# A change to a kernel

A Trainium2 kernel in raw Bass. Each change is traced through the code before it is run; then its result is given, and at the end why.

## The inputs

The reference program's inputs, by name, type and shape:

~~~text
x: float32 [64, 256, 256]
ctx_1024: float32 [64, 120, 256]
mask_Bx1xS2_bk0: bool [64, 1, 120]
L0_xattn_W_out: float32 [256, 256]
L0_xattn_scale: float32 []
L0_xattn_log_C: float32 []
L0_ffn_cn_w1: float32 [256, 256]
L0_ffn_cn_b1: float32 [256]
L0_ffn_cn_w2: float32 [256, 128]
L0_ffn_cn_b2: float32 [128]
L0_ffn_cn_w3: float32 [128, 64]
L0_ffn_cn_b3: float32 [64]
L0_ffn_cn_w4: float32 [64, 1]
L0_ffn_cn_b4: float32 [1]
L0_ffn_gc_w1: float32 [256, 128]
L0_ffn_gc_b1: float32 [128]
L0_ffn_gc_w2: float32 [128, 64]
L0_ffn_gc_b2: float32 [64]
L0_ffn_gc_w3: float32 [64, 1]
L0_ffn_gc_b3: float32 [1]
L0_ffn_adaptive_range: float32 [1]
~~~

## The kernel

This version passes the check below. Parts that the changes do not touch are left out, as marked.

~~~python
from contextlib import ExitStack
import concourse.bass as bass
from concourse import mybir
ALU = mybir.AluOpType
ACT = mybir.ActivationFunctionType
AX = mybir.AxisListType
F32 = mybir.dt.float32
F16 = mybir.dt.float16
U8 = mybir.dt.uint8
P = 128
EPS = 1e-5
MASKED = -1e30
EXP_ROOM = 64.0
Q_SCALE = 256.0
K_SCALE = 256.0
# ... lines 16 to 18 left out
        self.eng, self.seen = eng, {}
# ... lines 20 to 23 left out
def xattn_ffn_kernel(nc, x, ctx, mask, W_out, scale, log_C,
                     cn_w1, cn_b1, cn_w2, cn_b2, cn_w3, cn_b3, cn_w4, cn_b4,
                     gc_w1, gc_b1, gc_w2, gc_b2, gc_w3, gc_b3, adaptive_range, out):
    NB, S, E = x.shape
    KEYS = ctx.shape[1]
    H, DH = 16, 16
    TT = S // P
    EK = E // P
# ... lines 32 to 34 left out
    SLOT = 2 * DH
    M2, M3 = cn_w2.shape[1], cn_w3.shape[1]
    G1, G2 = gc_w1.shape[1], gc_w2.shape[1]
    GROUP = 8
    CB = 4
    CT = CB * S
    HALF = CT // 2
    CYCLES = 3
    LAG = 3
    XR = 16
    NLOAD = 4
    BANK = 512
    NGROUPS = NB // GROUP
    with ExitStack() as stack:
# ... lines 49 to 55 left out
        wo_in = sb("wo_in", [P, EK, E])
        wo_t = sb("wo_t", [P, EK, E])
        w1 = sb("w1", [P, EK, E])
        w2 = sb("w2", [P, EK, M2])
        w3 = sb("w3", [P, M3])
        w4col = sb("w4col", [P, 1])
        w4rep = sb("w4rep", [P, 2, P])
        g1 = sb("g1", [P, EK, G1])
# ... lines 64 to 66 left out
        b1 = sb("b1", [P, EK])
        b2 = sb("b2", [P, 1])
        b3 = sb("b3", [P, 1])
# ... lines 70 to 72 left out
        half_b4 = sb("half_b4", [P, 1])
# ... lines 74 to 76 left out
        cs_tok = sb("cs_tok", [P, 1])
# ... lines 78 to 82 left out
        mask_u8 = sb("mask_u8", [NB, KEYS], U8)
        mask_f = sb("mask_f", [NB, KEYS])
        exp_bias = sb("exp_bias", [KEYS, NB])
        xy = sb("xy", [P, XR, TT * E])
        cbuf = sb("cbuf", [KEYS, NLOAD, E])
        va = sb("va", [KEYS, 3, H, SLOT])
        stats1 = sb("stats1", [P, TT, 6])
        mv1 = sb("mv1", [P, 2, TT, 2])
        rstd1 = sb("rstd1", [P, 2, TT])
        var1 = sb("var1", [P, TT])
        var2 = sb("var2", [P, TT])
        minus_half = sb("minus_half", [P, TT])
        q_hat = sb("q_hat", [P, TT, E])
        q_hl = sb("q_hl", [P, 2, TT, PAIRS, 2, 2, 2 * DH], F16)
        k_max = sb("k_max", [KEYS, 1])
        k_amax = sb("k_amax", [KEYS, 1])
        k_inv = sb("k_inv", [KEYS, 1])
        t_scale = sb("t_scale", [KEYS, 4, 1])
        k_hat = sb("k_hat", [KEYS, E])
        kz = sb("kz", [KEYS, 2, H, 2, 2, 2 * DH], F16)
        q_st = sb("q_st", [P, 2, PAIRS, S], F16)
        k_st = sb("k_st", [P, 2, H, KEYS], F16)
        probs = sb("probs", [KEYS, 2, H, S])
        o_t = sb("o_t", [P, 2, NG, S])
        inv_sum = sb("inv_sum", [P, TT, H])
        o_tok = sb("o_tok", [P, TT, E])
        of_t = sb("of_t", [P, EK, S])
        stats2 = sb("stats2", [P, TT, 6])
        mv2 = sb("mv2", [P, TT, 2])
        rstd2 = sb("rstd2", [P, TT])
        f_hat = sb("f_hat", [P, TT, E])
        f_t = sb("f_t", [P, EK, GROUP * S])
        f_sum = sb("f_sum", [P, EK, GROUP])
        h1 = sb("h1", [P, 2, EK, CT])
        h2 = sb("h2", [P, 2, CT])
        h3 = sb("h3", [P, 2, HALF])
        coup = sb("coup", [P, 2, CT])
        move = sb("move", [P, EK, CT])
        gh1 = sb("gh1", [P, GROUP])
        gh2 = sb("gh2", [P, GROUP])
        gth = sb("gth", [P, GROUP])
        cs_batch = sb("cs_batch", [P, GROUP])
        ps = stack.enter_context(nc.psum_tensor("ps", [P, 8, BANK], F32))
        ps_flat = ps[:].rearrange("p b n -> p (b n)")
        SCORE_BANKS = ((0, 1), (2, 3))
# ... lines 128 to 133 stand in the diff
        s_mask = sem("s_mask")
        s_ldx = [sem(f"s_ldx{n}") for n in range(NLOAD)]
        s_ldc = [sem(f"s_ldc{n}") for n in range(NLOAD)]
        s_st = [sem(f"s_st{n}") for n in range(XR)]
        s_pool0, s_vec0, s_act0, s_pe0 = sem("s_pool0"), sem("s_vec0"), sem("s_act0"), sem("s_pe0")
        s_va = sem("s_va")
        s_stats = sem("s_stats")
        s_mv = sem("s_mv")
        s_var, s_var2 = sem("s_var"), sem("s_var2")
        s_rstd = sem("s_rstd")
        s_qhat = sem("s_qhat")
        s_qhi = sem("s_qhi")
        s_qlo = sem("s_qlo")
        s_qhl, s_kz = sem("s_qhl"), sem("s_kz")
        s_kmax, s_kamax, s_kinv = sem("s_kmax"), sem("s_kamax"), sem("s_kinv")
        s_tsc = sem("s_tsc")
        s_khat, s_khi, s_klo = sem("s_khat"), sem("s_khi"), sem("s_klo")
# ... lines 151 to 164 left out
        s_stats2, s_mv2, s_rstd2, s_fhat = sem("s_stats2"), sem("s_mv2"), sem("s_rstd2"), sem("s_fhat")
        s_ftr = sem("s_ftr")
        s_ft = sem("s_ft")
        s_l1 = sem("s_l1")
        s_h1 = sem("s_h1")
        s_l2 = sem("s_l2")
        s_h2 = sem("s_h2")
        s_l3, s_h3 = sem("s_l3"), sem("s_h3")
        s_l4, s_th = sem("s_l4"), sem("s_th")
        s_coup = sem("s_coup")
        s_move = sem("s_move")
        s_upd = sem("s_upd")
# ... lines 177 to 183 left out
        weight_loads = [
            (wo_in[:], W_out.rearrange("(k p) f -> p k f", p=P)),
            (w1[:], cn_w1.rearrange("(k p) f -> p k f", p=P)),
            (w2[:], cn_w2.rearrange("(k p) f -> p k f", p=P)),
            (w3[:], cn_w3),
            (w4col[0:M3, :], cn_w4), (w4col[M3:P, :], cn_w4),
# ... lines 190 to 192 left out
            (b1[:, 0:1], col(cn_b1[0:P])), (b1[:, 1:2], col(cn_b1[P:E])),
            (b2[:], col(cn_b2)),
            (b3[0:M3, :], col(cn_b3)), (b3[M3:P, :], col(cn_b3)),
# ... lines 196 to 198 left out
        for n, one in enumerate((scale, log_C, cn_b4, gc_b3, adaptive_range)):
            weight_loads.append((scal[:, n:n + 1], one.partition_broadcast(P)))
        n_weights = 16 * len(weight_loads)
        def slots():
            for i in range(-2, NB + LAG + 1):
                yield "attention", i
                done = i - LAG
                if done >= 0 and (done + 1) % GROUP == 0:
                    yield "ffn", done // GROUP
        def passes(g):
            n = g * CYCLES * 2
            for cyc in range(CYCLES):
                yield cyc, n + 2 * cyc, n + 2 * cyc + 1
        @block.sync
        def _(eng):
            wait = Waits(eng)
            eng.dma_start(mask_u8[:], mask.rearrange("b a k -> b (a k)")).then_inc(s_mask, 16)
            def load(b):
                if b >= XR:
                    wait(s_st[b % XR], 16 * (b // XR))
                if b >= NLOAD:
                    wait(s_stats, 2 * (b - NLOAD + 1))
                eng.dma_start(xy[:, b % XR, :], x[b].rearrange("(p t) e -> p (t e)", t=TT)) \
                   .then_inc(s_ldx[b % NLOAD], 16)
                if b >= NLOAD:
                    wait(s_khat, b - NLOAD + 1)
                    wait(s_va, b - NLOAD + 1)
                eng.dma_start(cbuf[:, b % NLOAD, :], ctx[b]).then_inc(s_ldc[b % NLOAD], 16)
            for kind, i in slots():
                if kind == "attention":
# ... lines 229 to 234 left out
                    elif 0 <= i + 4 < NB and i >= -1:
                        load(i + 4)
                else:
                    for b in range(i * GROUP, (i + 1) * GROUP):
                        wait(s_res, b + 1)
                        eng.dma_start(out[b].rearrange("(p t) e -> p (t e)", t=TT), xy[:, b % XR, :]) \
                           .then_inc(s_st[b % XR], 16)
            for n in range(XR):
                eng.wait_ge(s_st[n], 16 * (NB // XR))
        @block.gpsimd
        def _(eng):
# ... lines 246 to 256 left out
            eng.memset(minus_half[:], -0.5).then_inc(s_pool0, 1)
            wait(s_pool0, 8)
            def prepare(b):
                wait(s_mv, 2 * (b + 1))
                if b >= 2:
                    wait(s_qhat, 2 * (b - 1))
                wait(s_rstd, b)
                eng.tensor_scalar(var1[:], mv1[:, b % 2, :, 1], EPS, None, ALU.add).then_inc(s_var, 1)
                wait(s_var, b + 1)
                eng.tensor_tensor(rstd1[:, b % 2, :], var1[:], minus_half[:], ALU.pow).then_inc(s_rstd, 1)
                wait(s_ldc[b % NLOAD], 16 * (b // NLOAD + 1))
                if b >= 3:
# ... lines 269 to 286 stand in the diff
            wait(s_pool0, 8)
            eng.tensor_copy(ident16[:], ident[:]).then_inc(s_vec0, 1)
            wait(s_mask, 16)
            eng.tensor_copy(mask_f[:], mask_u8[:]).then_inc(s_vec0, 1)
            def constants():
                wait(s_w, n_weights)
                eng.memset(w4rep[:], 0.0).then_inc(s_vec0, 1)
                eng.tensor_scalar(half_b4[:], scal[:, 2:3], 0.5, None, ALU.mult).then_inc(s_vec0, 1)
                eng.tensor_scalar(half_gb3[:], scal[:, 3:4], 0.5, None, ALU.mult).then_inc(s_vec0, 1)
                eng.tensor_scalar(sign_ar[:], scal[:, 4:5], sign[:, 0:1], None, ALU.mult).then_inc(s_vec0, 1)
                eng.tensor_scalar(cs_base[:], sign[:], 0.1, None, ALU.mult).then_inc(s_vec0, 1)
                eng.tensor_scalar(u_scale[:], scal[:, 0:1], 1.0 / (Q_SCALE * K_SCALE * DH ** 0.5), None, ALU.mult) \
                   .then_inc(s_vec0, 1)
                eng.tensor_scalar(g3rep[0:G2, :], ones[0:G2, :], g3col[0:G2, 0:1], None, ALU.mult).then_inc(s_vec0, 1)
                wait(s_vec0, 9)
                eng.tensor_scalar(w4rep[0:M3, 0, :], ones[0:M3, :], w4col[0:M3, 0:1], None, ALU.mult).then_inc(s_vec0, 1)
                eng.tensor_scalar(w4rep[M3:P, 1, :], ones[M3:P, :], w4col[M3:P, 0:1], None, ALU.mult).then_inc(s_vec0, 1)
                eng.tensor_scalar(cs_tok[:], sign_ar[:], 0.3, None, ALU.mult).then_inc(s_vec0, 1)
                eng.tensor_scalar(cs_glob[:], sign_ar[:], 0.7, None, ALU.mult).then_inc(s_vec0, 1)
                wait(s_act0, 1)
                eng.tensor_scalar(shift[:], clip[:], -EXP_ROOM, 0.0, ALU.add, ALU.max).then_inc(s_vec0, 1)
                wait(s_pe0, 2)
                eng.tensor_copy(wo_t[:].rearrange("p k e -> p (k e)"), banks(X_BANK)).then_inc(s_vec0, 1)
                wait(s_vec0, 15)
                eng.tensor_scalar(exp_bias[:], banks(TR_BANK)[0:KEYS, 0:NB], MASKED, shift[0:KEYS, 0:1],
                                  ALU.mult, ALU.subtract).then_inc(s_vec0, 1)
            def stats(b):
                wait(s_ldx[b % NLOAD], 16 * (b // NLOAD + 1))
                for t in range(TT):
                    wait(s_mv, 2 * b)
                    eng.bn_stats(stats1[:, t, :], xy[:, b % XR, t * E:(t + 1) * E]).then_inc(s_stats, 1)
                if b >= 2:
                    wait(s_rstd, b - 1)
                    wait(s_qhat, 2 * (b - 1))
                for t in range(TT):
                    wait(s_stats, 2 * b + t + 1)
                    eng.bn_aggr(mv1[:, b % 2, t, :], stats1[:, t, :]).then_inc(s_mv, 1)
            def key_max(b):
                wait(s_ldc[b % NLOAD], 16 * (b // NLOAD + 1))
                wait(s_kamax, b)
                eng.tensor_reduce(k_max[:], cbuf[:, b % NLOAD, :], AX.X, ALU.max, apply_absolute_value=True) \
                   .then_inc(s_kmax, 1)
            def key_scale(b):
                wait(s_kmax, b + 1)
                wait(s_tsc, b)
                eng.tensor_scalar(k_amax[:], k_max[:], TINY, None, ALU.max).then_inc(s_kamax, 1)
            def key_inverse(b):
                wait(s_kamax, b + 1)
                wait(s_khat, b)
                eng.reciprocal(k_inv[:], k_amax[:]).then_inc(s_kinv, 1)
                if b >= 4:
# ... lines 338 to 348 stand in the diff
                return bass.AP(z.tensor, z.offset, [list(z.ap[0]), [2 * HEAD, PAIRS], [HEAD + DH, 2], [1, DH]])
            def key_high(b):
                wait(s_khat, b + 1)
                if b >= 2:
                    wait(s_ktr, 2 * (b - 1))
                eng.tensor_copy(kz_heads(b, 0), k_hat[:].rearrange("k (p j d) -> k p j d", j=2, d=DH)) \
                   .then_inc(s_khi, 1)
            def key_low(b):
                wait(s_khi, b + 1)
                eng.tensor_tensor(kz_heads(b, 1), k_hat[:].rearrange("k (p j d) -> k p j d", j=2, d=DH),
                                  kz_heads(b, 0), ALU.subtract).then_inc(s_klo, 1)
# ... lines 360 to 372 stand in the diff
            def query_high(b):
                wait(s_qhat, 2 * (b + 1))
                if b >= 2:
                    wait(s_qtr, 2 * (b - 1))
                eng.tensor_scalar(q_part(b, 0), q_pairs, Q_SCALE, None, ALU.mult).then_inc(s_qhi, 1)
            def query_low(b):
                wait(s_qhi, b + 1)
                eng.scalar_tensor_tensor(q_part(b, 1), q_pairs, Q_SCALE, q_part(b, 0),
                                         ALU.mult, ALU.subtract).then_inc(s_qlo, 1)
            def query_twice(b):
                wait(s_qlo, b + 1)
                both = q_hl[:, b % 2].rearrange("p t a r h d -> p (t a) r (h d)")
                eng.tensor_copy(both[:, :, 1, :], both[:, :, 0, :]).then_inc(s_qhl, 1)
            def q_stack(b, t):
# ... lines 387 to 389 left out
                eng.tensor_copy(q_st[:, b % 2, :, t * P:(t + 1) * P],
                                banks(TR_BANK).bitcast(F16).rearrange("p (a q) -> p a q", q=P)).then_inc(s_qst, 1)
            def k_stack(b, n):
                wait(s_ktr, 2 * b + n + 1)
                if b >= 2:
                    wait(s_score, NG * (b - 1))
                eng.tensor_copy(k_st[:, b % 2, n * PAIRS:(n + 1) * PAIRS, :],
                                banks(TR_BANK).bitcast(F16)[:, 0:PAIRS * KEYS].rearrange("p (a q) -> p a q", q=KEYS)) \
                   .then_inc(s_kst, 1)
            def divide(b):
                for t in range(TT):
                    heads = banks(PV_BANKS[t]).rearrange("p (h s) -> p h s", s=SLOT)
# ... lines 402 to 404 left out
                for t in range(TT):
                    heads = banks(PV_BANKS[t]).rearrange("p (h s) -> p h s", s=SLOT)
                    wait(s_inv, 2 * b + t + 1)
                    wait(s_oftr, b)
                    eng.tensor_tensor(o_tok[:, t, :].rearrange("p (h d) -> p h d", d=DH), heads[:, :, 0:DH],
                                      inv_sum[:, t, :].unsqueeze(2).to_broadcast([P, H, DH]), ALU.mult) \
                       .then_inc(s_otok, 1)
            def attn_features(b):
                wait(s_oftr, b + 1)
                wait(s_proj, b)
                eng.tensor_copy(of_t[:].rearrange("p k q -> p (k q)"), banks(X_BANK)).then_inc(s_oft, 1)
            def residual(b):
                wait(s_proj, b + 1)
                eng.tensor_tensor(xy[:, b % XR, :], xy[:, b % XR, :], banks(X_BANK), ALU.add).then_inc(s_y, 1)
            def stats_2(b):
                wait(s_y, b + 1)
                wait(s_mv2, 2 * b)
                for t in range(TT):
                    eng.bn_stats(stats2[:, t, :], xy[:, b % XR, t * E:(t + 1) * E]).then_inc(s_stats2, 1)
                wait(s_rstd2, b)
                wait(s_fhat, 2 * b)
# ... lines 426 to 454 stand in the diff
                   .then_inc(s_res, 1)
# ... lines 456 to 494 stand in the diff
                        query_low(new)
# ... lines 496 to 503 stand in the diff
                            wait(s_gact, 3 * (i + 1))
                            eng.tensor_scalar(cs_batch[:], gth[:], cs_glob[:, 0:1], cs_base[:, 0:1],
                                              ALU.mult, ALU.add).then_inc(s_gcs, 1)
                            wait(s_gcs, i + 1)
                        update(i, 0, na)
                        update(i, 1, nb)
                    for b in range(i * GROUP, i * GROUP + CB):
                        results(b)
                    late = list(range(i * GROUP + CB, (i + 1) * GROUP))
# ... lines 513 to 515 left out
        def _(eng):
# ... lines 517 to 519 left out
            def tanh(b, n):
                wait(s_score, NG * b + n + 1)
                wait(s_tsc, b + 1)
                if b >= 2:
                    wait(s_pv, 2 * (b - 2) + n // 2 + 1)
                first = SCORE_BANKS[n % 2][0]
                eng.activation(probs[:, b % 2, n * HG:(n + 1) * HG, :].rearrange("k h q -> k (h q)"),
                               banks(first, 2)[0:KEYS, :], ACT.Tanh, scale=t_scale[:, b % 4, :]).then_inc(s_tanh, 1)
            def exp(b, n):
                wait(s_tanh, NG * b + 2 * n + 2)
                p = probs[:, b % 2, 2 * n * HG:2 * (n + 1) * HG, :].rearrange("k h q -> k (h q)")
                eng.activation(p, p, ACT.Exp, scale=clip[0:KEYS, 0:1], bias=exp_bias[:, b:b + 1]).then_inc(s_exp, 1)
            def attn_out(b, n):
                wait(s_pv, 2 * b + n + 1)
                if b >= 2:
                    wait(s_otr, 2 * (b - 1))
                eng.activation(o_t[:, b % 2, 2 * n:2 * n + 2, :].rearrange("p c q -> p (c q)"),
                               banks(PV_BANKS[n]), ACT.Copy).then_inc(s_ot, 1)
            def features(b):
                wait(s_ftr, b + 1)
                if b >= GROUP:
                    g = b // GROUP
                    wait(s_back, g * GROUP)
                    wait(s_glob, 3 * g)
                at = b % GROUP
                for k in range(EK):
# ... lines 546 to 555 stand in the diff
                wait(s_l2, 2 * n + half + 1)
                if n >= 2:
                    wait(s_l3, n - 1)
                eng.activation(h2[:, chunk, half * HALF:(half + 1) * HALF], banks(PV_BANKS[half]), ACT.Gelu,
                               bias=b2[:, 0:1]).then_inc(s_h2, 1)
# ... lines 561 to 588 stand in the diff
                        gelu1(na, 0)
                        if cyc == 0:
                            wait(s_glob, 3 * i + 1)
                            eng.activation(gh1[:], glob[:, 0:GROUP], ACT.Gelu, bias=gb1[:, 0:1], scale=1.0 / S) \
                               .then_inc(s_gact, 1)
                        gelu1(nb, 1)
                        if cyc == 0:
                            wait(s_glob, 3 * i + 2)
                            eng.activation(gh2[0:G2, :], glob[0:G2, GROUP:2 * GROUP], ACT.Gelu, bias=gb2[0:G2, 0:1]) \
                               .then_inc(s_gact, 1)
                        gelu2(na, 0, 0)
                        gelu2(na, 0, 1)
                        if cyc == 0:
                            wait(s_glob, 3 * i + 3)
                            if i:
# ... lines 604 to 615 stand in the diff
            reader = {}
            def claim(*which):
                for bank in which:
                    if bank in reader:
                        wait(*reader[bank])
            def read_by(s, n, *which):
                for bank in which:
                    reader[bank] = (s, n)
            wait(s_pool0, 4)
            wait(s_w, n_weights)
            for k in range(EK):
                for m in range(EK):
                    last = eng.transpose(banks(X_BANK)[:, k * E + m * P:k * E + (m + 1) * P],
                                         wo_in[:, m, k * P:(k + 1) * P], ident[:])
            last.then_inc(s_pe0, 1)
            wait(s_vec0, 2)
            eng.transpose(banks(TR_BANK)[0:KEYS, 0:NB], mask_f[:], ident[0:NB, 0:NB]).then_inc(s_pe0, 1)
            read_by(s_vec0, 16, X_BANK, TR_BANK)
            def query_stack(b, t):
                wait(s_qhl, b + 1)
                claim(TR_BANK)
                dst = banks(TR_BANK).bitcast(F16)
                for pair in range(PAIRS):
                    last = eng.transpose(dst[:, pair * P:(pair + 1) * P],
                                         q_hl[:, b % 2, t, pair].rearrange("p r h d -> p (r h d)"), ident16[:])
                last.then_inc(s_qtr, 1)
                read_by(s_qst, 2 * b + t + 1, TR_BANK)
            def key_stack(b, n):
                wait(s_kz, b + 1)
                claim(TR_BANK)
                dst = banks(TR_BANK).bitcast(F16)
                for j in range(PAIRS):
                    last = eng.transpose(dst[:, j * KEYS:(j + 1) * KEYS],
                                         kz[:, b % 2, n * PAIRS + j].rearrange("k h r d -> k (h r d)"),
                                         ident16[0:KEYS, 0:KEYS])
                last.then_inc(s_ktr, 1)
                read_by(s_kst, 2 * b + n + 1, TR_BANK)
            def scores(b, n):
                wait(s_qst, 2 * (b + 1))
                wait(s_kst, 2 * b + n // 2 + 1)
                pair_of_banks = SCORE_BANKS[n % 2]
                claim(*pair_of_banks)
                for j in range(HG):
                    h = n * HG + j
                    last = eng.matmul(banks(pair_of_banks[0], 2)[0:KEYS, j * S:(j + 1) * S],
                                      k_st[:, b % 2, h, :], q_st[:, b % 2, h // 2, :], start=True, stop=True)
                last.then_inc(s_score, 1)
                read_by(s_tanh, NG * b + n + 1, *pair_of_banks)
            def weighted_values(b, n):
                wait(s_exp, 2 * b + n + 1)
                wait(s_va, b + 1)
                claim(PV_BANKS[n])
                for c in (2 * n, 2 * n + 1):
                    for j in range(HG):
                        h = c * HG + j
                        last = eng.matmul(banks(PV_BANKS[n])[j * SLOT:(j + 1) * SLOT, (c % 2) * S:(c % 2 + 1) * S],
                                          va[:, b % 3, h, :], probs[:, b % 2, h, :], start=True, stop=True,
                                          tile_position=(0, j * SLOT))
                last.then_inc(s_pv, 1)
                read_by(s_ot, 2 * b + n + 1, PV_BANKS[n])
            def attn_to_tokens(b):
                wait(s_ot, 2 * (b + 1))
                for t in range(TT):
                    claim(PV_BANKS[t])
                    for c in range(NG):
                        last = eng.transpose(banks(PV_BANKS[t])[:, c * P:(c + 1) * P],
                                             o_t[:, b % 2, c, t * P:(t + 1) * P], ident[:])
                    last.then_inc(s_otr, 1)
                    read_by(s_otok, 2 * b + t + 1, PV_BANKS[t])
            def attn_to_features(b):
                wait(s_otok, 2 * (b + 1))
                claim(X_BANK)
                for k in range(EK):
                    for t in range(TT):
                        last = eng.transpose(banks(X_BANK)[:, k * S + t * P:k * S + (t + 1) * P],
                                             o_tok[:, t, k * P:(k + 1) * P], ident[:])
                last.then_inc(s_oftr, 1)
                read_by(s_oft, b + 1, X_BANK)
            def project(b):
                wait(s_oft, b + 1)
                claim(X_BANK)
                for t in range(TT):
                    for k in range(EK):
                        last = eng.matmul(banks(X_BANK)[:, t * E:(t + 1) * E], of_t[:, k, t * P:(t + 1) * P],
                                          wo_t[:, k, :], start=(k == 0), stop=(k == EK - 1))
                last.then_inc(s_proj, 1)
                read_by(s_y, b + 1, X_BANK)
            def norm_to_features(b):
                wait(s_fhat, 2 * (b + 1))
                claim(X_BANK)
                for k in range(EK):
                    for t in range(TT):
                        last = eng.transpose(banks(X_BANK)[:, k * S + t * P:k * S + (t + 1) * P],
                                             f_hat[:, t, k * P:(k + 1) * P], ident[:])
# ... lines 710 to 729 stand in the diff
                for k in range(EK):
                    last = eng.matmul(banks(PV_BANKS[half]), w2[:, k, :], h1[:, chunk, k, half * HALF:(half + 1) * HALF],
                                      start=(k == 0), stop=(k == EK - 1))
                last.then_inc(s_l2, 1)
# ... lines 734 to 753 stand in the diff
                    wait(s_ft, 2 * (g + 1) * GROUP)
                    claim(TR_BANK)
                    for k in range(EK):
                        last = eng.matmul(dst[:, 0:GROUP], g1[:, k, :], f_sum[:, k, :], start=(k == 0), stop=(k == EK - 1))
                else:
                    wait(s_gact, 3 * g + layer)
                    if layer == 1:
                        last = eng.matmul(dst[0:G2, GROUP:2 * GROUP], g2[:], gh1[:], start=True, stop=True)
                    else:
                        last = eng.matmul(dst[:, 2 * GROUP:3 * GROUP], g3rep[0:G2, :], gh2[0:G2, :],
                                          start=True, stop=True)
# ... lines 765 to 771 stand in the diff
                    for k in range(EK):
                        last = eng.transpose(banks(bank)[:, t * E + k * P:t * E + (k + 1) * P],
                                             f_t[:, k, at * S + t * P:at * S + (t + 1) * P], ident[:])
                last.then_inc(s_back, 1)
                read_by(s_res, b + 1, bank)
            late = []
            for kind, i in slots():
                if kind == "attention":
                    nxt, done, old = i + 1, i - 1, i - 2
# ... lines 781 to 786 stand in the diff
                    if ahead:
# ... lines 788 to 815 stand in the diff
                        if cyc == 0:
                            global_net(i, 0)
                        layer1(i, nb, 1)
                        if cyc == 0:
                            global_net(i, 1)
                        layer2(na, 0, 0)
# ... lines 822 to 831 stand in the diff
                    for b in range(first, first + CB):
                        to_tokens(b, na)
                    late = [(b, nb) for b in range(first + CB, first + GROUP)]
            for b, n in late:
                to_tokens(b, n)
_INS = ['x', 'ctx_1024', 'mask_Bx1xS2_bk0', 'L0_xattn_W_out', 'L0_xattn_scale', 'L0_xattn_log_C',
# ... lines 838 to 857 left out
~~~

## The check

Each version is built for the chip and then run in the instruction-level simulator with its race detector on. The run must end, and the outputs must be finite and agree with the reference within bounds. A version can fail by a data race, a semaphore race, a deadlock, NaN or inf, wrong values, a read of memory that it has not written, or a refusal by the build. The simulator fills memory that was never written with NaN and refuses most reads of bytes that still belong to an earlier tile. The race detector takes semaphore waits and drains, with what follows from them, as order. Queue order serves between TensorE's matmuls and transposes, except in the row-tile case below; on another engine it does not order a compute instruction's write after an earlier compute instruction's read, whatever the distance. It also counts as data races, when nothing orders them, two engines on one PSUM bank and 32-partition quadrant, reads included; two matmuls from different row tiles of one tiling mode into one bank and quadrant; and two Pool instructions in which different Q7 cores both read or both write the same 16 partitions, the cores being counted from each operand's start partition. A wait on an engine's compute instruction covers its earlier compute instructions. Most reads of SBUF or PSUM bytes last written under another tensor's name are refused, padding included.

## Change 1, to the kernel above

~~~diff
--- before.py
+++ after.py
@@ -128,6 +128,8 @@
         PV_BANKS = (4, 5)
         TR_BANK = 6
         X_BANK = 7
+        L3_BANKS = (6, 5)
+        L4_BANKS = (6, 4)
         def banks(first, n=1):
             return ps_flat[:, first * BANK:(first + n) * BANK]
         s_w = sem("s_w")
@@ -269,18 +271,38 @@
                     wait(s_pv, 2 * (b - 2))
                 eng.tensor_scalar(va[:, b % 3, :, 0:DH], cbuf[:, b % NLOAD, :].rearrange("k (h d) -> k h d", d=DH),
                                   1.0, None, ALU.mult).then_inc(s_va, 1)
+            def query_hat(b):
+                wait(s_rstd, b + 1)
+                wait(s_qlo, b)
+                for t in range(TT):
+                    eng.tensor_scalar(q_hat[:, t, :], xy[:, b % XR, t * E:(t + 1) * E],
+                                      mv1[:, b % 2, t, 0:1], rstd1[:, b % 2, t:t + 1],
+                                      ALU.subtract, ALU.mult).then_inc(s_qhat, 1)
+            def key_hat(b):
+                wait(s_kinv, b + 1)
+                wait(s_klo, b)
+                eng.tensor_scalar(k_hat[:], cbuf[:, b % NLOAD, :], k_inv[:, 0:1], K_SCALE, ALU.mult, ALU.mult) \
+                   .then_inc(s_khat, 1)
+            def norm_2(b):
+                wait(s_mv2, 2 * (b + 1))
+                wait(s_fhat, 2 * b)
+                eng.tensor_scalar(var2[:], mv2[:, :, 1], EPS, None, ALU.add).then_inc(s_var2, 1)
+                wait(s_var2, b + 1)
+                eng.tensor_tensor(rstd2[:], var2[:], minus_half[:], ALU.pow).then_inc(s_rstd2, 1)
+                wait(s_rstd2, b + 1)
+                wait(s_ftr, b)
+                for t in range(TT):
+                    eng.tensor_scalar(f_hat[:, t, :], xy[:, b % XR, t * E:(t + 1) * E],
+                                      mv2[:, t, 0:1], rstd2[:, t:t + 1], ALU.subtract, ALU.mult).then_inc(s_fhat, 1)
             for kind, i in slots():
                 if kind != "attention":
                     continue
+                if 0 <= i - LAG < NB:
+                    norm_2(i - LAG)
                 if i + 2 < NB:
                     prepare(i + 2)
-                if 0 <= i - 2 < NB:
-                    b = i - 2
-                    wait(s_mv2, 2 * (b + 1))
-                    wait(s_fhat, 2 * b)
-                    eng.tensor_scalar(var2[:], mv2[:, :, 1], EPS, None, ALU.add).then_inc(s_var2, 1)
-                    wait(s_var2, b + 1)
-                    eng.tensor_tensor(rstd2[:], var2[:], minus_half[:], ALU.pow).then_inc(s_rstd2, 1)
+                    query_hat(i + 2)
+                    key_hat(i + 2)
         @block.vector
         def _(eng):
             wait = Waits(eng)
@@ -338,11 +360,6 @@
                     wait(s_tanh, NG * (b - 3))
                 eng.tensor_scalar(t_scale[:, b % 4, :], k_amax[:], u_scale[0:KEYS, 0:1], 1.0, ALU.mult, ALU.mult) \
                    .then_inc(s_tsc, 1)
-            def key_hat(b):
-                wait(s_kinv, b + 1)
-                wait(s_klo, b)
-                eng.tensor_scalar(k_hat[:], cbuf[:, b % NLOAD, :], k_inv[:, 0:1], K_SCALE, ALU.mult, ALU.mult) \
-                   .then_inc(s_khat, 1)
             HEAD = 4 * 2 * DH
             def kz_heads(b, part):
                 z = kz[:, b % 2, 0, part, 0, :]
@@ -360,13 +377,6 @@
             def key_twice(b):
                 wait(s_klo, b + 1)
                 eng.tensor_copy(kz[:, b % 2, :, :, 1, :], kz[:, b % 2, :, :, 0, :]).then_inc(s_kz, 1)
-            def query_hat(b):
-                wait(s_rstd, b + 1)
-                wait(s_qlo, b)
-                for t in range(TT):
-                    eng.tensor_scalar(q_hat[:, t, :], xy[:, b % XR, t * E:(t + 1) * E],
-                                      mv1[:, b % 2, t, 0:1], rstd1[:, b % 2, t:t + 1],
-                                      ALU.subtract, ALU.mult).then_inc(s_qhat, 1)
             q_pairs = q_hat[:].rearrange("p t (a d) -> p (t a) d", d=2 * DH)
             def q_part(b, part):
                 return q_hl[:, b % 2].rearrange("p t a r h d -> p (t a) r h d")[:, :, 0, part, :]
@@ -426,29 +436,27 @@
                 for t in range(TT):
                     wait(s_stats2, 2 * b + t + 1)
                     eng.bn_aggr(mv2[:, t, :], stats2[:, t, :]).then_inc(s_mv2, 1)
-            def norm_2(b):
-                wait(s_rstd2, b + 1)
-                wait(s_ftr, b)
-                for t in range(TT):
-                    eng.tensor_scalar(f_hat[:, t, :], xy[:, b % XR, t * E:(t + 1) * E],
-                                      mv2[:, t, 0:1], rstd2[:, t:t + 1], ALU.subtract, ALU.mult).then_inc(s_fhat, 1)
             def update(g, chunk, n):
-                wait(s_th, n + 1)
                 wait(s_gcs, g + 1)
-                for b in range(CB):
-                    c = coup[:, chunk, b * S:(b + 1) * S]
-                    eng.tensor_scalar(c, c, cs_tok[:, 0:1], cs_batch[:, chunk * CB + b:chunk * CB + b + 1],
-                                      ALU.mult, ALU.add).then_inc(s_coup, 1)
-                wait(s_coup, CB * (n + 1))
-                wait(s_upd, 2 * n)
-                tok = slice(chunk * CT, (chunk + 1) * CT)
-                for k in range(EK):
-                    eng.tensor_tensor(move[:, k, :], f_t[:, 1 - k, tok], coup[:, chunk, :], ALU.mult) \
-                       .then_inc(s_move, 1)
-                for k in range(EK):
-                    wait(s_move, 2 * n + EK)
-                    eng.tensor_tensor(f_t[:, k, tok], f_t[:, k, tok], move[:, k, :],
-                                      (ALU.add, ALU.subtract)[k]).then_inc(s_upd, 1)
+                for half in range(2):
+                    turn = 2 * n + half
+                    wait(s_th, turn + 1)
+                    for b in range(half * CB // 2, (half + 1) * CB // 2):
+                        c = coup[:, chunk, b * S:(b + 1) * S]
+                        eng.tensor_scalar(c, c, cs_tok[:, 0:1], cs_batch[:, chunk * CB + b:chunk * CB + b + 1],
+                                          ALU.mult, ALU.add).then_inc(s_coup, 1)
+                    wait(s_coup, (turn + 1) * CB // 2)
+                    if turn >= 2:
+                        wait(s_upd, EK * (turn - 1))
+                    tok = slice(chunk * CT + half * HALF, chunk * CT + (half + 1) * HALF)
+                    here = slice(half * HALF, (half + 1) * HALF)
+                    for k in range(EK):
+                        eng.tensor_tensor(move[:, k, here], f_t[:, 1 - k, tok], coup[:, chunk, here], ALU.mult) \
+                           .then_inc(s_move, 1)
+                    for k in range(EK):
+                        wait(s_move, EK * (turn + 1))
+                        eng.tensor_tensor(f_t[:, k, tok], f_t[:, k, tok], move[:, k, here],
+                                          (ALU.add, ALU.subtract)[k]).then_inc(s_upd, 1)
             def results(b):
                 wait(s_back, b + 1)
                 eng.tensor_tensor(xy[:, b % XR, :], xy[:, b % XR, :], banks(PV_BANKS[b % 2]), ALU.add) \
@@ -456,39 +464,35 @@
             late = []
             for kind, i in slots():
                 if kind == "attention":
-                    new, nxt, old = i + 2, i + 1, i - 2
-                    fresh, ahead, past = new < NB, 0 <= nxt < NB, 0 <= old < NB
+                    new, nxt, old, last = i + 2, i + 1, i - 2, i - LAG
+                    fresh, ahead, past, normed = new < NB, 0 <= nxt < NB, 0 <= old < NB, 0 <= last < NB
                     for b in late:
                         results(b)
                     late = []
+                    if normed:
+                        residual(last)
+                        stats_2(last)
                     if ahead:
                         q_stack(nxt, 0)
                     if past:
                         divide(old)
                     if fresh:
                         stats(new)
-                        key_max(new)
                     if i == -2:
                         constants()
                     if ahead:
                         q_stack(nxt, 1)
+                    if fresh:
+                        key_max(new)
+                        key_scale(new)
+                        key_inverse(new)
+                    if ahead:
+                        k_stack(nxt, 0)
                     if past:
                         attn_features(old)
                     if fresh:
-                        key_scale(new)
-                        query_hat(new)
-                        key_inverse(new)
-                    if ahead:
-                        k_stack(nxt, 0)
-                    if fresh:
-                        key_hat(new)
                         query_high(new)
-                    if past:
-                        residual(old)
-                    if fresh:
                         key_high(new)
-                    if past:
-                        stats_2(old)
                     if ahead:
                         k_stack(nxt, 1)
                     if fresh:
@@ -496,8 +500,6 @@
                         key_low(new)
                         query_twice(new)
                         key_twice(new)
-                    if past:
-                        norm_2(old)
                 else:
                     for cyc, na, nb in passes(i):
                         if cyc == 0:
@@ -546,10 +548,10 @@
                     eng.activation(f_t[:, k, at * S:(at + 1) * S], banks(X_BANK)[:, k * S:(k + 1) * S],
                                    ACT.Identity, accum_out=f_sum[:, k, at:at + 1]).then_inc(s_ft, 1)
             def gelu1(n, chunk):
+                if n >= 2:
+                    wait(s_l2, 2 * (n - 1))
                 for m in range(EK):
                     wait(s_l1, 2 * n + m + 1)
-                    if n >= 2:
-                        wait(s_l2, 2 * (n - 1))
                     eng.activation(h1[:, chunk, m, :], banks(SCORE_BANKS[m][0], 2), ACT.Gelu, bias=b1[:, m:m + 1]) \
                        .then_inc(s_h1, 1)
             def gelu2(n, chunk, half):
@@ -561,28 +563,31 @@
             def gelu3(n, chunk):
                 wait(s_l3, n + 1)
                 if n >= 2:
-                    wait(s_l4, n - 1)
-                eng.activation(h3[:, chunk, :], banks(X_BANK), ACT.Gelu, bias=b3[:, 0:1]).then_inc(s_h3, 1)
-            def token_tanh(n, chunk):
-                wait(s_l4, n + 1)
+                    wait(s_l4, 2 * (n - 1))
+                eng.activation(h3[:, chunk, :], banks(L3_BANKS[chunk]), ACT.Gelu, bias=b3[:, 0:1]).then_inc(s_h3, 1)
+            def token_tanh(n, chunk, half):
+                wait(s_l4, 2 * n + half + 1)
                 if n >= 2:
-                    wait(s_move, 2 * (n - 1))
-                eng.activation(coup[:, chunk, :], banks(TR_BANK, 2), ACT.Tanh, scale=0.5, bias=half_b4[:, 0:1]) \
-                   .then_inc(s_th, 1)
+                    wait(s_move, EK * (2 * (n - 2) + half + 1))
+                eng.activation(coup[:, chunk, half * HALF:(half + 1) * HALF], banks(L4_BANKS[half]), ACT.Tanh,
+                               scale=0.5, bias=half_b4[:, 0:1]).then_inc(s_th, 1)
             wait(s_vec0, 16)
             for kind, i in slots():
                 if kind == "attention":
                     on, past = 0 <= i < NB, 0 <= i - 1 < NB
-                    for n in range(2):
-                        if on:
-                            tanh(i, 2 * n)
-                        if n == 0 and 0 <= i - LAG < NB:
-                            features(i - LAG)
-                        if on:
-                            tanh(i, 2 * n + 1)
-                            exp(i, n)
-                        if past:
-                            attn_out(i - 1, n)
+                    if on:
+                        tanh(i, 0)
+                        tanh(i, 1)
+                        exp(i, 0)
+                    if past:
+                        attn_out(i - 1, 1)
+                    if on:
+                        tanh(i, 2)
+                        tanh(i, 3)
+                        exp(i, 1)
+                        attn_out(i, 0)
+                    if 0 <= i - LAG < NB:
+                        features(i - LAG)
                 else:
                     glob = banks(TR_BANK)
                     for cyc, na, nb in passes(i):
@@ -604,12 +609,14 @@
                                 wait(s_gcs, i)
                             eng.activation(gth[:], glob[:, 2 * GROUP:3 * GROUP], ACT.Tanh, scale=0.5,
                                            bias=half_gb3[:, 0:1]).then_inc(s_gact, 1)
+                        gelu2(nb, 1, 0)
                         gelu3(na, 0)
-                        gelu2(nb, 1, 0)
-                        token_tanh(na, 0)
                         gelu2(nb, 1, 1)
+                        token_tanh(na, 0, 0)
+                        token_tanh(na, 0, 1)
                         gelu3(nb, 1)
-                        token_tanh(nb, 1)
+                        token_tanh(nb, 1, 0)
+                        token_tanh(nb, 1, 1)
         @block.tensor
         def _(eng):
             wait = Waits(eng)
@@ -710,20 +717,22 @@
                 last.then_inc(s_ftr, 1)
                 read_by(s_ft, 2 * (b + 1), X_BANK)
             def layer1(g, n, chunk):
-                if n >= 2 * CYCLES * g + 2:
-                    wait(s_upd, 2 * (n - 1))
-                else:
+                if n < 2 * CYCLES * g + 2:
                     wait(s_ft, 2 * (g * GROUP + (chunk + 1) * CB))
                 for m in range(EK):
-                    pair_of_banks = SCORE_BANKS[m]
-                    claim(*pair_of_banks)
-                    for half in range(2):
+                    claim(*SCORE_BANKS[m])
+                for half in range(2):
+                    if n >= 2 * CYCLES * g + 2:
+                        wait(s_upd, EK * (2 * (n - 2) + half + 1))
+                    tok = chunk * CT + half * HALF
+                    for m in range(EK):
                         for k in range(EK):
-                            tok = chunk * CT + half * HALF
-                            last = eng.matmul(banks(pair_of_banks[half]), w1[:, k, m * P:(m + 1) * P],
+                            last = eng.matmul(banks(SCORE_BANKS[m][half]), w1[:, k, m * P:(m + 1) * P],
                                               f_t[:, k, tok:tok + HALF], start=(k == 0), stop=(k == EK - 1))
-                    last.then_inc(s_l1, 1)
-                    read_by(s_h1, 2 * n + m + 1, *pair_of_banks)
+                        if half:
+                            last.then_inc(s_l1, 1)
+                for m in range(EK):
+                    read_by(s_h1, 2 * n + m + 1, *SCORE_BANKS[m])
             def layer2(n, chunk, half):
                 wait(s_h1, 2 * (n + 1))
                 claim(PV_BANKS[half])
@@ -734,20 +743,20 @@
                 read_by(s_h2, 2 * n + half + 1, PV_BANKS[half])
             def layer3(n, chunk):
                 wait(s_h2, 2 * (n + 1))
-                claim(X_BANK)
+                claim(L3_BANKS[chunk])
                 for half in range(2):
-                    last = eng.matmul(banks(X_BANK)[half * M3:(half + 1) * M3, :], w3[:],
+                    last = eng.matmul(banks(L3_BANKS[chunk])[half * M3:(half + 1) * M3, :], w3[:],
                                       h2[:, chunk, half * HALF:(half + 1) * HALF], start=True, stop=True,
                                       tile_position=(0, half * M3))
                 last.then_inc(s_l3, 1)
-                read_by(s_h3, n + 1, X_BANK)
+                read_by(s_h3, n + 1, L3_BANKS[chunk])
             def layer4(n, chunk):
                 wait(s_h3, n + 1)
-                claim(TR_BANK, X_BANK)
                 for half in range(2):
-                    last = eng.matmul(banks(TR_BANK + half), w4rep[:, half, :], h3[:, chunk, :], start=True, stop=True)
-                last.then_inc(s_l4, 1)
-                read_by(s_th, n + 1, TR_BANK, X_BANK)
+                    claim(L4_BANKS[half])
+                    eng.matmul(banks(L4_BANKS[half]), w4rep[:, half, :], h3[:, chunk, :], start=True, stop=True) \
+                       .then_inc(s_l4, 1)
+                    read_by(s_th, 2 * n + half + 1, L4_BANKS[half])
             def global_net(g, layer):
                 dst = banks(TR_BANK)
                 if layer == 0:
@@ -765,7 +774,7 @@
                 last.then_inc(s_glob, 1)
                 read_by(s_gact, 3 * g + layer + 1, TR_BANK)
             def to_tokens(b, n):
-                wait(s_upd, 2 * (n + 1))
+                wait(s_upd, EK * 2 * (n + 1))
                 bank, at = PV_BANKS[b % 2], b % GROUP
                 claim(bank)
                 for t in range(TT):
@@ -781,6 +790,7 @@
                     on, ahead, past, older = 0 <= i < NB, 0 <= nxt < NB, 0 <= done < NB, 0 <= old < NB
                     if on:
                         scores(i, 0)
+                        scores(i, 1)
                     for b, n in late:
                         to_tokens(b, n)
                     late = []
@@ -788,28 +798,25 @@
                         query_stack(nxt, 0)
                     if older:
                         attn_to_tokens(old)
+                    if ahead:
+                        query_stack(nxt, 1)
+                    if past:
+                        weighted_values(done, 1)
+                    if on:
+                        scores(i, 2)
+                        scores(i, 3)
+                    if ahead:
+                        key_stack(nxt, 0)
+                    if older:
+                        attn_to_features(old)
                     if 0 <= i - LAG < NB:
                         norm_to_features(i - LAG)
                     if on:
-                        scores(i, 1)
+                        weighted_values(i, 0)
                     if ahead:
-                        query_stack(nxt, 1)
-                    if older:
-                        attn_to_features(old)
-                    if past:
-                        weighted_values(done, 0)
-                    if on:
-                        scores(i, 2)
-                    if ahead:
-                        key_stack(nxt, 0)
+                        key_stack(nxt, 1)
                     if older:
                         project(old)
-                    if past:
-                        weighted_values(done, 1)
-                    if on:
-                        scores(i, 3)
-                    if ahead:
-                        key_stack(nxt, 1)
                 else:
                     for cyc, na, nb in passes(i):
                         layer1(i, na, 0)
@@ -822,10 +829,10 @@
                         layer2(na, 0, 1)
                         if cyc == 0:
                             global_net(i, 2)
+                        layer2(nb, 1, 0)
                         layer3(na, 0)
-                        layer2(nb, 1, 0)
+                        layer2(nb, 1, 1)
                         layer4(na, 0)
-                        layer2(nb, 1, 1)
                         layer3(nb, 1)
                         layer4(nb, 1)
                     first = i * GROUP
~~~

### Trace

1. Hunks in order.
- Bank constants: `L3_BANKS = (6, 5)`, `L4_BANKS = (6, 4)`.
- Pool gains `query_hat`, `key_hat`, `norm_2` (buffers q_hat, k_hat, f_hat; s_qhat, s_khat, s_fhat). Its slot order becomes norm_2(i-3), prepare(i+2), query_hat, key_hat.
- Vector loses those three. `update` goes by halves (coup, move, f_t; s_coup, s_upd, s_move), and residual and stats_2 move to i-LAG.
- Scalar: gelu1's wait is hoisted, gelu3 and token_tanh change banks and counts, attention is reordered.
- Tensor: layer1 goes half-outer, layer3/4 change banks, to_tokens' count changes, both orders change.

2. Pool operands. All of q_hat, k_hat, f_hat, xy, cbuf, mv1, rstd1, k_inv lie in SBUF. The Trainium skill's PSUM page bars GpSimd from PSUM only, and no operand here is there. Each tensor starts at partition 0, so a Q7 core stays on its own 16 partitions. var2 and rstd2 were on Pool already.

3. `query_hat(b)` overwrites q_hat. Its readers are query_high (s_qhi) and query_low (s_qlo); `wait(s_qlo, b)` covers both, as a wait covers earlier Vector work. It reads mv1 after `wait(s_rstd, b + 1)`. Does that carry the s_ldx order for xy? prepare waited `s_mv` 2(b+1), and bn_aggr follows bn_stats, which waited s_ldx: closed. bn_aggr overwriting mv1 waits `s_qhat, 2*(b-1)`, which covers batch b-2, and prepare waits the same before rstd1.

4. `key_hat(b)` waits s_kinv b+1 and s_klo b. k_hat readers are key_high and key_low: covered. k_inv rewrite waits `s_khat, b`. cbuf reload: load waits `s_khat` and `s_va` for b-3, batch b-4's count: right. key_max also reads cbuf, but k_hat follows k_inv, which follows k_max: ordered. xy reload at b-16 waits s_st; stores wait s_res.

5. Could the load of cbuf or xy deadlock with s_stats? Pool and Vector within slot i: Pool does norm_2(i-3), needing s_mv2 from stats_2(i-3) early in Vector slot i. Vector residual(i-3) needs project(i-3). PE project(old=i-2) runs at the end of slot i, so project(i-3) ended in slot i-1. Closed.

6. PE slot i against Vector slot i. PE: scores(i,0), scores(i,1) need s_qst 2(i+1) and s_kst 2i+1, from Vector slot i-1. query_stack(i+1,0) needs s_qhl i+2, which is query_twice(i+1) at the end of Vector slot i-1. Vector residual(i-3), then q_stack(nxt,0). divide(i-2) needs attn_to_tokens(i-2): it needs s_ot 2(i-1). Scalar attn_out(i-2,0) in slot i-2, attn_out(i-2,1) in slot i-1 after weighted_values(i-2,1) in PE slot i-1. Fine.
PE query_stack(nxt,1) claims TR_BANK on q_stack(nxt,0), early Vector. weighted_values(i-1,1) needs exp(i-1,1), last Scalar slot, and claims bank 5, read by divide(i-2). Vector divide comes before q_stack(nxt,1). scores(i,2) claims tanh(i,0). tanh(i,0) needs s_tsc i+1, given in slot i-2. scores(i,3) the same; key_stack(nxt,0) claims q_stack(nxt,1).

7. attn_to_features(i-2) waits s_otok and claims X_BANK, whose last reader is s_y for i-3, residual at the top of Vector slot i: order good. norm_to_features(i-3) waits `s_fhat`, and claims X_BANK, read by s_oft i-1, attn_features(i-2). Vector's attn_features comes after key_max/key_scale/key_inverse and k_stack(nxt,0); key_scale needs `s_tsc, b`, earlier. No Pool wait on these paths blocks: key_inverse waits s_khat b (prior slot). Pool norm_2 f_hat waits `s_ftr, b`, norm_to_features of slot i-1.
weighted_values(i,0) needs exp(i,0): Scalar has tanh(i,0), tanh(i,1), exp(i,0) first. It claims bank 4, last read by divide(i-2). Then key_stack(nxt,1) claims k_stack(nxt,0); project(i-2) claims s_ft 2(i-2), features(i-3), placed last in Scalar's slot after attn_out(i,0), which needs weighted_values(i,0), already issued. Closed.

8. Is o_t safe? attn_out(b) waits `s_otr, 2*(b-1)`, covering b-2; attn_out(i,0) at slot i needs attn_to_tokens(i-2), slot i early. probs: tanh(b,n) waits `s_pv, 2*(b-2)+n//2+1`. For n=0, s_pv 2b-3 = weighted_values(b-2,0). s_pv order by PE: (i-1,1),(i,0): monotone. Vector high conversions: query_high(new) waits Pool query_hat(new), which needs Pool norm_2 first, then prepare: `va` waits `s_pv, 2*(b-2)` on a printed line under `if b >= 3`; with b=i+2 it needs 2i, all of weighted_values through i-1, in PE slot i ahead of anything needing query_high(new). Closed.

9. Batch 0 under LAG: residual(b) at slot b+3; slots run to NB+3, so the last i-3 = NB-1 sits at NB+2. Features likewise. FFN at done=i-3 follows slot i. xy ring: at slot i store waits. Loads of i+4 wait s_st of i-12; ffn g is done after slot 8g+10, batch 8g+7 stored. At slot i=12, b=16 needs batch 0, stored after slot 10. The depth is unchanged.

10. FFN bank claims. Pass na: layer1(na) on 0–3, layer1(nb) claims s_h1 of na. layer2 on 4,5. `layer3(na)` uses bank 6, claiming TR_BANK's s_gact in cycle 0, last cycle's s_th otherwise. gelu3(na) frees 6. layer2(nb,1) claims bank 5. layer4(na): bank 6 after s_h3; bank 4 after s_h2 of layer2(nb,0). layer3(nb) on 5 claims s_h2 of (nb,1). layer4(nb) claims 6 (token_tanh(na,0)), 4 (token_tanh(na,1)).
Scalar: gelu2(nb,0), gelu3(na), gelu2(nb,1), tanh(na,0), tanh(na,1), gelu3(nb), tanh(nb,0/1). Same sequence as PE: no inversion. layer2 next cycle claims bank 4 s_th, bank 5 s_h3 of nb. layer3's two halves go to PSUM partitions 0 and 64 upward, column tiles only, K full.

11. Does global_net meet stale claims? glob layer 0 claims TR_BANK after attention. Layers 1, 2 write bank 6 while Scalar may read its earlier columns; each waits `s_gact, 3*g + layer`. For the reader map, layer 2 registers s_gact 3g+3; layer3(na) claims it.

12. `update`: turn = 2n+half. Each turn adds 2 to s_coup, wait (turn+1)*2: n=0 half 0 gives 2, half 1 gives 4. s_move and s_upd gain 2 per turn; `wait(s_move, EK*(turn+1))` gives 2, 4. Could turn+1's moves overwrite move while read? Same half returns at turn+2, waiting `s_upd, EK*(turn-1)`, i.e. turns through turn-2: exact. f_t hazard: the add on k=0 overwrites f_t[0], read by move k=1; s_move full covers it. A next turn touches other tokens. For the same tokens two passes (four turns) later, does the read see s_upd? Turn t waited turns through t-2: covered.
coup overwrite by token_tanh(n, half) waits `EK*(2*(n-2)+half+1)`: n=2, half 0 → 2, turn 0's moves. h1: gelu1 waits `s_l2, 2*(n-1)`, both layer2 of n-2.

13. layer1 later trips: n=2 half 0 waits s_upd 2, half 1 waits 4: turns 0, 1. In half 0 the f_t update of the other half runs elsewhere. But the update overwrites f_t that earlier layer1(n-2) read: update follows s_th through s_l4, PE in order: closed. s_l1 increments both fall in half 1, m=0 and m=1, after each bank pair's four matmuls: gelu1(m) waits 2n+m+1. Are m=1's bank writes concurrent with gelu on m=0's banks? Different banks. Each accumulation group closes (k=0,1) before another starts in its bank.
to_tokens waits EK*2*(n+1) = 4(n+1), both turns of n.

14. FFN to attention borders. After FFN, scores claim SCORE banks (s_h1); late to_tokens use banks 4,5, claim s_th / s_h3. But `scores(i,1)` now precedes late to_tokens: only s_tanh/s_h1 claims, satisfied. X_BANK's first user after FFN is attn_to_features, claiming s_y. At FFN entry, attention's bank readers: bank 4 was written by weighted_values(i,0), read by attn_out(i,0) (s_ot 2i+1) in the same slot; layer2(half 0) claims it. Bank 5 claims s_otok. PE's later attn_to_tokens reclaims. read_by for X: project left s_y i-1, residual in the next slot, and FFN now does not touch bank 7. Closed, and this explains the new banks.
read_by s_ot for bank 4 then overwritten by FFN results is safe since o_t holds the data. weighted_values(i,1) for i comes one slot later, after late to_tokens claims bank 5; weighted_values claims s_res: Vector runs late results first.

15. FFN's Vector `residual(last)` in the next slot writes xy of its own batch; results touch others. f_t rewrite: features waits s_back g*GROUP and s_glob. At slot i=11 features(8) needs s_back 8, with late to_tokens early in PE slot 11; their results are at Vector's head. stats_2's xy read after `wait(s_y, b+1)`; stats2 reuse waits s_mv2 2b; mv2 rewrite waits s_rstd2 b and s_fhat 2b. f_hat reads mv2 and xy; results(b) later writes xy: s_back→s_upd→s_ft→s_ftr→s_fhat, transitively ordered.
norm_2's var2 rewrite waits s_fhat 2b, its own engine's, so rstd2 readers are done.

16. Forecast: every pair examined has a closing wait. The riskiest new access is bank 7 held across the FFN until residual, closed by layer3/4 leaving `X_BANK` and by its s_y claim. Left-out lines (divide's inverse sums, query stack's waits) remain a residue. A pass is expected.

Verdict before the run: it passes the check (chance of passing: 82 in 100).

### Result

The version passed the check.

## Why change 1 passed

A near version deadlocked:

~~~text
DeadlockException: Deadlock detected!
simulate(): machine quiescent with 45 timeline(s) still parked — deadlock:
  core 0 I-10601: parked on SemWait { wait: SyncWait { sync_type: semaphore, id: 163, ant_name: Some("s_y"), wait_mode: sem_ge_imm, wait_value: Some(9), wait_reg: None }, receive_overhead_ns: 29 }
  core 0 I-138: parked on SemWait { wait: SyncWait { sync_type: semaphore, id: 185, ant_name: Some("s_res"), wait_mode: sem_ge_imm, wait_value: Some(1), wait_reg: None }, receive_overhead_ns: 0 }
[cut]
~~~

From that version to this one:

~~~diff
--- before.py
+++ after.py
@@ -129,4 +129,5 @@
         TR_BANK = 6
         X_BANK = 7
+        L3_BANKS = (6, 5)
         L4_BANKS = (6, 4)
         def banks(first, n=1):
@@ -564,5 +565,5 @@
                 if n >= 2:
                     wait(s_l4, 2 * (n - 1))
-                eng.activation(h3[:, chunk, :], banks(X_BANK), ACT.Gelu, bias=b3[:, 0:1]).then_inc(s_h3, 1)
+                eng.activation(h3[:, chunk, :], banks(L3_BANKS[chunk]), ACT.Gelu, bias=b3[:, 0:1]).then_inc(s_h3, 1)
             def token_tanh(n, chunk, half):
                 wait(s_l4, 2 * n + half + 1)
@@ -743,11 +744,11 @@
             def layer3(n, chunk):
                 wait(s_h2, 2 * (n + 1))
-                claim(X_BANK)
+                claim(L3_BANKS[chunk])
                 for half in range(2):
-                    last = eng.matmul(banks(X_BANK)[half * M3:(half + 1) * M3, :], w3[:],
+                    last = eng.matmul(banks(L3_BANKS[chunk])[half * M3:(half + 1) * M3, :], w3[:],
                                       h2[:, chunk, half * HALF:(half + 1) * HALF], start=True, stop=True,
                                       tile_position=(0, half * M3))
                 last.then_inc(s_l3, 1)
-                read_by(s_h3, n + 1, X_BANK)
+                read_by(s_h3, n + 1, L3_BANKS[chunk])
             def layer4(n, chunk):
                 wait(s_h3, n + 1)
~~~

The weak point is bank 7 across the feed-forward block. Vector's attention slot now runs `residual(last)` with `last = i - LAG`, but PE ends the slot with `project(old)`, `old = i - 2`. The first "ffn" follows slot 10. There `project(8)` has done `read_by(s_y, b + 1, X_BANK)` with 9, while Vector has run only `residual(0)` to `residual(7)`, so s_y stands at 8. `residual(8)` comes in slot 11, behind the whole FFN on Vector.

`L3_BANKS = (6, 5)` with `claim(L3_BANKS[chunk])` keeps this harmless. No FFN matmul claims bank 7, so `project(8)`'s result stays there until `residual(8)`.

The near version kept `claim(X_BANK)` in `layer3`, a wait for s_y 9. Vector's `update` waits s_th, which needs `layer4`, which needs that `layer3`. The cycle is closed. The message shows the wait that closes it and one stuck behind it: a wait on s_y for 9, likely `layer3`'s claim, and one on s_res for 1, likely the first store's wait. The rule comes from the code: a claim must not wait on an instruction its reader's engine issues only after work needing the claimant. The kernel before the change had `residual(old)` in the same slot as `project(old)`, ahead of the FFN.

On a chip. No chip run of this version is shown, and a pass in the simulator leaves that open.

The trace in hindsight. The forecast was right. Step 14 decided it: "project left s_y i-1, residual in the next slot, and FFN now does not touch bank 7"; the near version's run confirms this wait would be fatal.

Step 14 is false in three places. "late to_tokens use banks 4,5, claim s_th / s_h3": the first two `to_tokens` calls inside the FFN, for batches 0 and 1 of the group, claim those, and the late ones claim the s_res that the earlier `to_tokens` registered. "Bank 5 claims s_otok" at FFN entry: `weighted_values(done, 1)` follows `attn_to_tokens(old)`, so the entry is s_ot 2i. For the later slot, "weighted_values claims s_res": `attn_to_tokens` claims that, and registers s_otok on bank 5, which `weighted_values` claims; in slot 11 that is s_otok 20. Both banks stay ordered.

Step 16 left `divide`'s inverse sums open, on left-out lines; the pass settles that doubt for the simulator.

To carry over. When a consumer is moved to a later pipeline slot, list the PSUM banks its producer still holds at the end of the earlier slot, and check that no block between the two slots claims one of them while the consumer's engine waits on that block.
